# A change to a kernel

A Trainium2 kernel in raw Bass. Each change is traced through the code before it is run; then its result is given, and at the end why.

## The inputs

The reference program's inputs, by name, type and shape:

~~~text
x: float32 [16, 128, 128]
ctx_1024: float32 [16, 77, 128]
condB_pt: float32 [16]
condB_tau: float32 [16]
fside_BxS2_0: float32 [16, 77]
_lenS2: int32 [16]
L0_xcond_W_a: float32 [128, 128]
L0_xcond_W_c: float32 [128, 256]
L0_ffn_W1: float32 [8, 128, 512]
L0_ffn_b1: float32 [8, 512]
L0_ffn_W2: float32 [8, 512, 128]
L0_ffn_b2: float32 [8, 128]
L0_ffn_Wr: float32 [128, 8]
L0_ffn_br: float32 [8]
L0_ffn_gamma: float32 [128]
L0_ffn_beta: float32 [128]
L1_xcond_Wq: float32 [128, 128]
L1_xcond_bq: float32 [128]
L1_xcond_Wk: float32 [128, 128]
L1_xcond_bk: float32 [128]
L1_xcond_Wv: float32 [128, 128]
L1_xcond_bv: float32 [128]
L1_xcond_Wo: float32 [128, 128]
L1_xcond_bo: float32 [128]
L1_ffn_weight: float32 [128, 128]
L1_ffn_bias: float32 [128]
L2_xcond_Wq: float32 [128, 128]
L2_xcond_bq: float32 [128]
L2_xcond_Wk: float32 [128, 128]
L2_xcond_bk: float32 [128]
L2_xcond_Wv: float32 [128, 128]
L2_xcond_bv: float32 [128]
L2_xcond_Wo: float32 [128, 128]
L2_xcond_bo: float32 [128]
L2_ffn_W1: float32 [8, 128, 256]
L2_ffn_b1: float32 [8, 256]
L2_ffn_W3: float32 [8, 128, 256]
L2_ffn_b3: float32 [8, 256]
L2_ffn_W2: float32 [8, 256, 128]
L2_ffn_b2: float32 [8, 128]
L2_ffn_Wg: float32 [128, 8]
L2_ffn_bg: float32 [8]
L2_ffn_Wf: float32 [128, 128]
L2_ffn_bf: float32 [128]
L3_xcond_Wq: float32 [128, 128]
L3_xcond_bq: float32 [128]
L3_xcond_Wk: float32 [128, 128]
L3_xcond_bk: float32 [128]
L3_xcond_Wv: float32 [128, 128]
L3_xcond_bv: float32 [128]
L3_xcond_Wo: float32 [128, 128]
L3_xcond_bo: float32 [128]
L3_ffn_Wr: float32 [128, 4]
L3_ffn_br: float32 [4]
L3_ffn_We1: float32 [4, 128, 512]
L3_ffn_be1: float32 [4, 512]
L3_ffn_We2: float32 [4, 512, 128]
L3_ffn_be2: float32 [4, 128]
~~~

## The kernel

This version passes the check below. Parts that the changes do not touch are left out, as marked.

~~~python
from contextlib import ExitStack
import concourse.bass as bass
from concourse import mybir
F32 = mybir.dt.float32
BF16 = mybir.dt.bfloat16
I32 = mybir.dt.int32
U32 = mybir.dt.uint32
ACT = mybir.ActivationFunctionType
ALU = mybir.AluOpType
AX = mybir.AxisListType.X
NB = 16
T = 128
D = 128
# ... lines 14 to 16 left out
G = 4
NG = NB // G
Q4 = 4
F0 = 512
C0 = F0 // 128
# ... lines 22 to 26 left out
ROW_COUNTS = (("delta", NB), ("L0_ffn_b2", 8), ("L2_ffn_b2", 8), ("L3_ffn_be2", 4), ("L0_ffn_br", 1),
# ... lines 28 to 31 left out
ROW = {name: sum(n for _, n in ROW_COUNTS[:i]) for i, (name, _) in enumerate(ROW_COUNTS)}
NROWS = sum(n for _, n in ROW_COUNTS)
# ... lines 34 to 39 stand in the diff
        self.base, self.count, self.loop = 0, 0, None
    def link(self, instruction):
        self.count += 1
        instruction.then_inc(self.semaphore, 1)
        self.engine.wait_ge(self.semaphore, self.base + self.count)
# ... lines 45 to 52 left out
        self.base, self.count = self.loop[0] + (t - lo) * per_step, 0
    def leave(self, hi):
        start, lo, per_step = self.loop
        assert self.count == per_step, self.count
        self.base, self.count, self.loop = start + (hi - lo) * per_step, 0, None
def after(engine, semaphore, value):
    if not isinstance(value, int) or value > 0:
        engine.wait_ge(semaphore, value)
# ... lines 61 to 70 left out
def spread(ap, axis, n):
    shape = list(ap.shape)
    return ap.unsqueeze(axis).broadcast_to(shape[:axis] + [n] + shape[axis:])
# ... lines 74 to 82 left out
        def _(pool):
            numbers = sorted(PHASE_SEMAPHORES)
            while numbers:
                n = 1
                while n < len(numbers) and numbers[n] == numbers[0] + n:
                    n += 1
                pool.sem_clear(range(numbers[0], numbers[0] + n))
                del numbers[:n]
    PHASE_SEMAPHORES.clear()
class Fp6:
    def __init__(self, sb, name, blocks):
        wide, narrow = [128, blocks, MX_BLOCK], [128, blocks]
        self.x = sb(name, wide)
        self.step, self.near, self.off = sb(name + "_step", wide), sb(name + "_near", wide), sb(name + "_off", wide)
        self.scale, self.inverse = sb(name + "_scale", narrow), sb(name + "_inverse", narrow)
# ... lines 98 to 119 left out
def allocate(nc, ctx):
    r = Resident()
    def sb(name, shape, dt=F32):
        return ctx.enter_context(nc.sbuf_tensor(name, shape, dt))
# ... lines 124 to 126 left out
    r.ident = sb("ident", [128, 128])
    r.ones128 = sb("ones128", [16, 128])
    r.ones3 = sb("ones3", [128, 128], BF16)
    r.bias3 = sb("bias3", [128, NROWS, 128], BF16)
    r.head_mask = sb("head_mask", [D, H])
    r.tau = sb("tau", [128, NB])
    r.hid_cols = sb("hid_cols", [128, NCOLS])
    r.half_exp = sb("half_exp", [128, 8])
    r.eps = sb("eps", [128, 8])
    r.iota8 = sb("iota8", [128, 8])
    r.turned = {}
    for L in (1, 2, 3):
# ... lines 139 to 155 left out
    r.L3_We2 = sb("L3_We2", [128, 4, C0, D])
    r.L3_Wr = sb("L3_Wr", [D, 4])
    r.gamma = sb("gamma", [128, D])
# ... lines 159 to 165 stand in the diff
    r.banks = ctx.enter_context(nc.psum_tensor("banks", [128, 8, 512], F32))
    r.bank = [r.banks[:, i, :] for i in range(8)]
# ... lines 168 to 170 left out
def setup(nc, r, a, masks, raw):
    with ExitStack() as ctx:
        def sb(name, shape, dt=F32):
            return ctx.enter_context(nc.sbuf_tensor(name, shape, dt))
        def sem(name):
            return signal(ctx, nc.semaphore(name))
# ... lines 177 to 191 left out
            def _(sp):
                sp.dma_start(r.ctx_rows[:, :, :], a["ctx_1024"].rearrange("b s d -> s b d")).then_inc(ctx_loaded, 16)
                sp.dma_start(wa_nat[:, :], a["L0_xcond_W_a"]).then_inc(wc_loaded, 16)
                sp.dma_start(wc_nat[:, :], a["L0_xcond_W_c"]).then_inc(wc_loaded, 16)
                for n, (c0, cn) in COL.items():
                    sp.dma_start(colstack[c0:c0 + cn, :], a[n].rearrange("e (c p) -> (e c) p", p=128)).then_inc(col_loaded, 16)
                sp.dma_start(r.x[:, :, :], a["x"].rearrange("b t d -> t b d")).then_inc(x_loaded, 16)
                sp.wait_ge(x_loaded, 16)
# ... lines 200 to 266 left out
class Norm:
    def __init__(self, nc, ctx, name, n, r, buffers=1):
        self.nc, self.n, self.r, self.buffers = nc, n, r, buffers
        self.stats = ctx.enter_context(nc.sbuf_tensor(name + "_stats", [128, buffers, n, 6], F32))
        self.moments = ctx.enter_context(nc.sbuf_tensor(name + "_moments", [128, buffers, n, 2], F32))
# ... lines 272 to 275 left out
        self.rstd_ready = signal(ctx, nc.semaphore(name + "_rstd_ready"))
    def take_moments(self, order, p, tiles):
        for k, x in enumerate(tiles):
            ins = self.nc.vector.bn_stats(self.stats[:, p, k, :], x)
        order.settle(ins)
        for k in range(self.n):
            ins = self.nc.vector.bn_aggr(self.moments[:, p, k, :], self.stats[:, p, k, :])
        ins.then_inc(self.moments_ready, 1)
    def take_rstd(self, pool, p, i):
# ... lines 285 to 287 left out
        self.nc.gpsimd.tensor_tensor(self.rstd[:, p, :], self.var_eps[:, p, :], self.r.half_exp[:, 0:self.n], ALU.pow).then_inc(self.rstd_ready, 1)
    def apply(self, p, outs, tiles):
        for k, (o, x) in enumerate(zip(outs, tiles)):
            ins = self.nc.vector.tensor_scalar(o, x, self.moments[:, p, k, 0:1], self.rstd[:, p, k:k + 1], ALU.subtract, ALU.mult)
        return ins
class Masks:
    def __init__(self, nc, ctx):
        def sb(name, shape, dt=F32):
            return ctx.enter_context(nc.sbuf_tensor("mask_" + name, shape, dt))
        self.keep, self.neg, self.gauss = sb("keep", [128, NB, S]), sb("neg", [128, NB, S]), sb("gauss", [128, NB, S])
        self.idx_i, self.idx = sb("idx_i", [128, S], I32), sb("idx", [128, S])
        self.start, self.end, self.len_f = sb("start", [128, NB]), sb("end", [128, NB]), sb("len_f", [128, NB])
        self.p_t, self.len_i = sb("p_t", [128, NB]), sb("len_i", [128, NB], I32)
class Raw:
    def __init__(self, nc, ctx):
        def sb(name, shape, dt=F32):
            return ctx.enter_context(nc.sbuf_tensor("raw_" + name, shape, dt))
        self.qkv = sb("qkv", [D, 9, D])
        self.wo = sb("wo", [D, 3, D])
        self.wo_perm = sb("wo_perm", [D, 3, 4, 4, DH])
        self.rows = sb("rows", [NROWS, 128])
        self.rest = [sb(f"rest{k}", [NROWS, 128]) for k in range(2)]
# ... lines 310 to 381 stand in the diff
            return ctx.enter_context(nc.sbuf_tensor("wa_" + name, shape, dt))
        def two(name, shape):
            return [sb(f"{name}{p}", shape) for p in range(2)]
        def sem(name):
            return signal(ctx, nc.semaphore("wa_" + name))
        norm = Norm(nc, ctx, "wa_norm", G, r, buffers=2)
        xn, xnT = sb("xn", [T, G, D]), two("xnT", [D, G, T])
        keys = two("keys", [D, G, S])
        probs, pT = two("probs", [T, G, S]), sb("pT", [S, G, T])
        mx, total, rtotal = sb("mx", [T, G]), sb("total", [T, G]), sb("rtotal", [T, G])
        context, upd = sb("context", [D, G, T]), sb("upd", [T, G, D])
        order_s = sem("dve_order")
        xn_ready, front_psum, keys_ready, scores_psum = sem("xn_ready"), sem("front_psum"), sem("keys_ready"), sem("scores_psum")
# ... lines 395 to 399 left out
        b_xnT, b_keys, b_scores, b_pT, b_context = r.bank[0:5]
        b_out = r.bank[5:7]
# ... lines 402 to 404 left out
        def tiles(n):
            return slice(n * G, n * G + G)
        with nc.Block() as block:
# ... lines 408 to 443 left out
            def _(pool):
                g_ = nc.gpsimd
                order = Chain(g_, pool_order_s)
                for n in range(NG):
                    norm.take_rstd(pool, n % 2, n)
                    if n == 1:
                        nc.gpsimd.memset(r.bias3[:, :, :].rearrange("p n w -> p (n w)").bitcast(U32), 0)
                        pool.wait_ge(rows_loaded, 16 * len(ROW_COUNTS))
                        parts, rest = raw.parts, raw.rest
# ... lines 453 to 456 left out
                        g_.tensor_copy(parts[:, 2, :], rest[1][:, :]).then_inc(parts_made, 1)
                pool.wait_ge(w_loaded, 16 * 12)
                for L in range(3):
                    g_.tensor_copy(raw.wo_perm[:, L, :, :, :], raw.wo[:, L, :].rearrange("p (g j e) -> p j g e", g=4, j=4))
                link = order.link
                link(g_.memset(r.earlier[:, :], 1.0))
                g_.affine_select(out=r.earlier[:, :], in_=r.earlier[:, :], compare_op=ALU.is_gt, fill=0.0, base=0,
# ... lines 464 to 472 stand in the diff
            def _(dve):
                order = Chain(nc.vector, order_s, sem("settled"))
                link, v = order.link, nc.vector
                for t in STEPS:
                    n = t + 1
                    if group(n):
                        dve.wait_ge(norm.rstd_ready, n + 1)
                        after(dve, front_psum, n)
                        norm.apply(n % 2, [xn[:, k, :] for k in range(G)], [r.x[:, n * G + k, :] for k in range(G)]).then_inc(xn_ready, 1)
                    n = t
                    if group(n):
# ... lines 484 to 490 left out
                        v.tensor_tensor(p[:, :, :], p[:, :, :], spread(mx[:, :], 2, S), ALU.subtract).then_inc(shifted, 1)
# ... lines 492 to 538 left out
            def _(pe):
                m = nc.tensor
                for t in STEPS:
# ... lines 542 to 569 left out
                    if group(n):
                        pe.wait_ge(xn_ready, n + 1)
# ... lines 572 to 574 left out
                        m.matmul(b_keys[:, 0:G * S], r.WaT[:, :], r.ctx_cols[:, tiles(n), :], start=True, stop=True).then_inc(front_psum, 1)
                    n = t - 1
                    if group(n):
                        pe.wait_ge(context_ready, n + 1)
                        for k in range(G):
# ... lines 580 to 586 stand in the diff
        def several(n, name, shape):
            return [sb(f"{name}{p}", shape) for p in range(n)]
        def sem(name):
            return signal(ctx, nc.semaphore(f"at{L}_" + name))
        Wq, Wk, Wv, Wo = (r.turned[f"{n}{L}"] for n in ("Wq", "Wk", "Wv", "Wo"))
        norm = Norm(nc, ctx, f"at{L}_norm", G, r, buffers=2)
        kT, v_nat, tau_bq = sb("kT", [D, NB, S]), sb("v_nat", [S, NB, D]), sb("tau_bq", [D, NB])
        xn, xnT, qT = several(2, "xn", [T, D]), several(2, "xnT", [D, T]), several(2, "qT", [D, T])
# ... lines 595 to 598 left out
        mx, total, rtotal = sb("mx", [T, H]), sb("total", [T, H]), several(2, "rtotal", [T, H])
# ... lines 600 to 606 left out
        xn_ready, front_psum, front_taken = sem("xn_ready"), sem("front_psum"), sem("front_taken")
# ... lines 608 to 616 left out
        def bias(row):
            return r.bias3[:, ROW[f"L{L}_xcond_{row}"], :]
# ... lines 619 to 624 stand in the diff
                for p in range(2):
# ... lines 626 to 628 left out
                for t in STEPS:
                    n = t - 1
                    if valid(n):
                        pool.wait_ge(rtotal_ready, n + 1)
                        e = exps[n % EB]
                        p_.tensor_tensor(e[:, :, :], e[:, :, :], spread(rtotal[n % 2][:, :], 2, S), ALU.mult).then_inc(probs_ready, 1)
                    n = t + 3
                    if valid(n):
                        pool.wait_ge(kT_ready, 1)
                        after(pool, scores_psum, n - 1)
                        p_.tensor_tensor(k_wide[n % 2][:, :, :], spread(kT[:, n, :], 1, Q4), spread(r.mask4[:, :], 2, S),
                                         ALU.mult).then_inc(k_wide_ready, 1)
# ... lines 641 to 656 left out
            def _(dve):
                v = nc.vector
                order = Chain(nc.vector, order_s, sem("settled"))
                def moments(i):
                    after(dve, xn_ready, 4 * (i - 1))
                    norm.take_moments(order, i % 2, [r.x[:, n, :] for n in range(i * G, i * G + G)])
# ... lines 663 to 823 left out
        def sb(name, shape, dt=F32):
            return ctx.enter_context(nc.sbuf_tensor("rf_" + name, shape, dt))
        def two(name, shape):
            return [sb(f"{name}{p}", shape) for p in range(2)]
        def sem(name):
            return signal(ctx, nc.semaphore("rf_" + name))
        E, K = 8, 2
        xn = sb("xn_all", [T, NB, D])
        w1 = two("w1_", [D, K, F0])
        norm = Norm(nc, ctx, "rf_norm", G, r, buffers=NG)
        means, mean_of = sb("means", [D, NB]), sb("mean_of", [T, 1])
        logits, p_all, best, which = sb("logits", [NB, E]), sb("p_all", [NB, E]), sb("best", [NB, E]), sb("which", [NB, E], U32)
# ... lines 836 to 839 left out
        expert = sb("expert", [128, NB, K], I32)
        onehot, picked = sb("onehot", [128, NB * K, E]), sb("picked", [128, NB * K, C0, E])
        b1 = sb("b1", [128, NB * K, C0])
        xc, xnT = two("xc", [T, D]), two("xnT", [D, T])
        hidden = [[sb(f"hidden{p}{k}", [128, C0, T]) for k in range(K)] for p in range(2)]
        y, part = two("y", [T, D]), sb("part", [T, D])
        norm2 = Norm(nc, ctx, "rf_norm2", 1, r, buffers=2)
        order_s, order2_s = sem("dve_order"), sem("dve_order2")
        xn_all_ready, means_psum, means_ready, logits_psum = sem("xn_all_ready"), sem("means_psum"), sem("means_ready"), sem("logits_psum")
# ... lines 849 to 851 left out
        xc_ready, xnT_psum, xnT_ready = sem("xc_ready"), sem("xnT_psum"), sem("xnT_ready")
        hidden_psum, hidden_ready, out_psum, y_ready, x_done = sem("hidden_psum"), sem("hidden_ready"), sem("out_psum"), sem("y_ready"), sem("x_done")
        z_ready = sem("z_ready")
        b_small, b_xnT, b_out = r.bank[0], r.bank[0], (r.bank[5], r.bank[6])
# ... lines 856 to 890 left out
                def moments(i):
                    norm.take_moments(order, i, [r.x[:, n, :] for n in range(i * G, i * G + G)])
# ... lines 893 to 1048 left out
        def sb(name, shape, dt=F32):
            return ctx.enter_context(nc.sbuf_tensor("ql_" + name, shape, dt))
        def sem(name):
            return signal(ctx, nc.semaphore("ql_" + name))
        NBL = D // MX_BLOCK
        norm = Norm(nc, ctx, "ql_norm", G, r, buffers=2)
# ... lines 1055 to 1115 left out
            def _(act):
                s = nc.scalar
                act.wait_ge(wdT_psum, 1)
                s.activation(wdT[:, :], b_wd[:, 0:D], ACT.Copy).then_inc(wdT_ready, 1)
                for n in range(NG):
                    act.wait_ge(xdT_psum, n + 1)
                    after(act, y_psum, n)
                    s.activation(xdT[:, :, :], b_xdT[:, :], ACT.Copy).then_inc(xdT_ready, 1)
# ... lines 1124 to 1139 left out
def gated_ffn(nc, r):
    with ExitStack() as ctx:
        def sb(name, shape, dt=F32):
            return ctx.enter_context(nc.sbuf_tensor("gf_" + name, shape, dt))
        def two(name, shape):
            return [sb(f"{name}{p}", shape) for p in range(2)]
        def sem(name):
            return signal(ctx, nc.semaphore("gf_" + name))
        E, C = 8, 2
        U = E * C
        norm = Norm(nc, ctx, "gf_norm", G, r)
        xn, xnT = sb("xn", [T, G, D]), sb("xnT", [D, G, T])
        logits, p_all, mx, total, rtotal = sb("logits", [T, G, E]), sb("p_all", [T, G, E]), sb("mx", [T, G]), sb("total", [T, G]), sb("rtotal", [T, G])
        best, which, which_f = sb("best", [T, G, E]), sb("which", [T, G, E], U32), sb("which_f", [T, G, 2])
        hit, gate = [sb(f"hit{k}", [T, G, E]) for k in range(2)], sb("gate", [T, G, E])
# ... lines 1155 to 1158 left out
        xn_ready, xnT_psum, xnT_ready, logits_psum, shifted, exps_ready = sem("xn_ready"), sem("xnT_psum"), sem("xnT_ready"), sem("logits_psum"), sem("shifted"), sem("exps_ready")
        h13_psum, h3_ready, u_ready, hidden_ready = sem("h13_psum"), sem("h3_ready"), sem("u_ready"), sem("hidden_ready")
        out_psum, mixed_in, mixedT_psum, mixedT_ready, y_psum, x_done = sem("out_psum"), sem("mixed_in"), sem("mixedT_psum"), sem("mixedT_ready"), sem("y_psum"), sem("x_done")
        b_h1, b_h3, b_out = r.bank[0:2], r.bank[2:4], r.bank[4:6]
        b_xnT, b_small = r.bank[6], r.bank[7]
        c1, _ = COL["L2_ffn_b1"]
        c3, _ = COL["L2_ffn_b3"]
        with nc.Block() as block:
            @block.gpsimd
            def _(pool):
                with pool.Fori(0, NG, 1) as g:
                    norm.take_rstd(pool, 0, g)
# ... lines 1171 to 1298 left out
            def _(pe):
                m = nc.tensor
                tokens = xnT[:, :, :].rearrange("p g t -> p (g t)")
                def turn_xn(g):
                    pe.wait_ge(xn_ready, g + 1)
                    after(pe, mixedT_ready, g - 1)
                    for k in range(G):
                        last = m.transpose(b_xnT[:, T * k:T * k + T], xn[:, k, :], r.ident[:, :])
                    last.then_inc(xnT_psum, 1)
                def logit(g):
                    pe.wait_ge(xnT_ready, g + 1)
                    after(pe, shifted, g)
                    for k in range(G):
                        last = m.matmul(b_small[:, E * k:E * k + E], xnT[:, k, :], r.L2_Wg[:, :], start=True, stop=True)
                    last.then_inc(logits_psum, 1)
# ... lines 1314 to 1361 left out
                group(NG - 1, last=True)
                turn_mixed(NG - 1)
                final(NG - 1)
def switch_ffn(nc, r, out):
# ... lines 1366 to 1431 stand in the diff
            def _(dve):
# ... lines 1433 to 1504 stand in the diff
                m = nc.tensor
# ... lines 1506 to 1533 stand in the diff
                        after(pe, hidden_ready, s)
                        for c in range(C):
                            last = m.matmul(b_h[(s + 1) % 2][:, T * c:T * c + T], w1[(s + 1) % 2][:, 128 * c:128 * c + 128], rowsT[(s + 1) % 2][:, :],
                                            start=True, stop=True)
                        last.then_inc(h_psum, 1)
                    n = s + 2
# ... lines 1540 to 1548 stand in the diff
                        for c in range(C):
                            last = m.matmul(b_out[s % 2][:, 0:D], hidden[s % 2][:, c, :], r.L3_We2[:, chosen, c, :], start=False, stop=(c == C - 1))
                        last.then_inc(out_psum, 1)
def build(nc, a, out):
    with ExitStack() as ctx:
# ... lines 1554 to 1559 left out
                window_attention(nc, r, masks, raw, a)
            routed_ffn(nc, r, raw)
# ... lines 1562 to 1568 stand in the diff
_INS = ['x', 'ctx_1024', 'condB_pt', 'condB_tau', 'fside_BxS2_0', '_lenS2', 'L0_xcond_W_a', 'L0_xcond_W_c',
        'L0_ffn_W1', 'L0_ffn_b1', 'L0_ffn_W2', 'L0_ffn_b2', 'L0_ffn_Wr', 'L0_ffn_br', 'L0_ffn_gamma', 'L0_ffn_beta',
# ... lines 1571 to 1591 left out
~~~

## The check

Each version is built for the chip and then run in the instruction-level simulator with its race detector on. The run must end, and the outputs must be finite and agree with the reference within bounds. A version can fail by a data race, a semaphore race, a deadlock, NaN or inf, wrong values, a read of memory that it has not written, or a refusal by the build. The simulator fills memory that was never written with NaN and refuses most reads of bytes that still belong to an earlier tile. The race detector takes semaphore waits and drains, with what follows from them, as order. Queue order serves between TensorE's matmuls and transposes, except in the row-tile case below; on another engine it does not order a compute instruction's write after an earlier compute instruction's read, whatever the distance. It also counts as data races, when nothing orders them, two engines on one PSUM bank and 32-partition quadrant, reads included; two matmuls from different row tiles of one tiling mode into one bank and quadrant; and two Pool instructions in which different Q7 cores both read or both write the same 16 partitions, the cores being counted from each operand's start partition. A wait on an engine's compute instruction covers its earlier compute instructions. Most reads of SBUF or PSUM bytes last written under another tensor's name are refused, padding included.

## Change 1, to the kernel above

~~~diff
--- before.py
+++ after.py
@@ -34,6 +34,8 @@
 COL = {"L0_ffn_b1": (0, 32), "L2_ffn_b1": (32, 16), "L2_ffn_b3": (48, 16), "L3_ffn_be1": (64, 16)}
 NCOLS = 80
 FFN0_LOADS, BIG_LOADS = 9, 7
+SF_WIDTH, SF_ROWS = 2 * 128 + 2, 9 * 1024
+BLANK = 1.0e6
 class Chain:
     def __init__(self, engine, semaphore, settled=None):
         self.engine, self.semaphore, self.settled = engine, semaphore, settled
@@ -159,7 +161,9 @@
     r.beta = sb("beta", [128, D])
     r.mask4 = sb("mask4", [D, 4])
     r.earlier, r.iota128 = sb("earlier", [128, 128], BF16), sb("iota128", [128, 128])
-    r.lane, r.code, r.tile_rows = sb("lane", [128, 1]), sb("code", [128, 2 * NB]), sb("tile_rows", [128, NB])
+    r.lane = sb("lane", [128, 1])
+    r.blank = sb("blank", [128, SF_WIDTH])
+    r.sf_scratch = nc.dram_tensor("sf_scratch", (SF_ROWS, SF_WIDTH), F32, kind="Internal").ap()
     r.count_i = sb("count_i", [128, 128], I32)
     r.ones_rows = sb("ones_rows", [128, 128], BF16)
     r.delta3 = sb("delta3", [128, NB, S], BF16)
@@ -310,72 +314,68 @@
         self.parts = sb("parts", [NROWS, 3, 128], BF16)
         self.bias_dram = nc.dram_tensor("bias_parts", (3, NROWS, 128), BF16, kind="Internal").ap()
 class Dispatch:
-    def __init__(self, nc, ctx, name, r, E, K, slots):
-        self.nc, self.r, self.E, self.K, self.slots = nc, r, E, K, slots
+    def __init__(self, nc, ctx, name, r, scratch, E, K, width, block):
+        self.nc, self.r, self.scratch, self.E, self.K, self.width, self.block = nc, r, scratch, E, K, width, block
+        self.slots = slots = (NB * T * K + E * (block - 1)) // block
+        self.parts = NB * T // block
         def sb(n, shape, dt=F32):
             return ctx.enter_context(nc.sbuf_tensor(f"{name}_{n}", shape, dt))
-        A = NB * K
-        self.hit = sb("hit", [T, K, NB, E])
-        self.taken = sb("taken", [T, NB + 1, E], BF16)
-        self.over, self.tiles = sb("over", [T, E, NB]), sb("tiles", [T, E])
-        self.run, self.start = sb("run", [T, 2, E + 4]), sb("start", [T, E])
-        self.where, self.places = sb("where", [T, NB, E]), sb("places", [T, K, NB, E])
-        self.pos, self.pos_i = sb("pos", [T, A]), sb("pos_i", [T, A], I32)
-        self.slot_i, self.slot, self.row = sb("slot_i", [T, A], I32), sb("slot", [T, A]), sb("row", [T, A])
-        self.row_hot = sb("row_hot", [T, A, 128], BF16)
-        self.slot_hot, self.value = sb("slot_hot", [T, A, slots], BF16), sb("value", [T, A, 2, slots], BF16)
-        self.later, self.expert_f, self.expert = sb("later", [T, slots, E]), sb("expert_f", [T, slots]), sb("expert", [T, slots], I32)
-        self.token, self.empty = sb("token", [128, slots]), sb("empty", [128, slots])
-        self.source, self.target = sb("source", [128, slots], I32), sb("target", [128, slots], I32)
-    def clear(self, v):
-        v.memset(self.taken[:, NB:NB + 1, :], 0.0)
-        return v.memset(self.run[:, :, :], 0.0)
-    def count(self, m, b_rank):
-        E = self.E
-        out = b_rank[:, 0:(NB + 1) * E].rearrange("p (b e) -> p b e", e=E)
-        m.matmul(out, self.r.earlier[:, :], self.taken[:, :, :], start=True, stop=False, skip_group_check=True)
+        self.rows = sb("rows", [T, NB, width])
+        self.hit, self.taken = sb("hit", [T, K, NB, E]), sb("taken", [T, NB, E], BF16)
+        self.where, self.places = sb("where", [T, G, E]), sb("places", [T, K, G, E])
+        self.pos, self.pos_i = sb("pos", [T, K, NB]), sb("pos_i", [T, K, NB], I32)
+        self.base, self.limits, self.first = sb("base", [T, E]), sb("limits", [T, self.parts]), sb("first", [T, slots])
+        self.over, self.parts_of = sb("over", [T, E, self.parts]), sb("parts_of", [T, E])
+        self.run, self.start, self.jump = sb("run", [T, 2, 2 * E]), sb("start", [T, E]), sb("jump", [T, E])
+        self.later, self.jumps = sb("later", [T, slots, E - 1]), sb("jumps", [T, slots, E - 1])
+        self.expert_f, self.expert = sb("expert_f", [T, slots]), sb("expert", [T, slots], I32)
+        self.offset_f, self.offset = sb("offset_f", [T, slots]), sb("offset", [T, slots], I32)
+    def constants(self, v):
+        line = self.r.iota128
+        v.memset(self.run[:, :, :], 0.0)
+        v.tensor_scalar(self.base[:, :], line[:, 0:self.E], float(NB * T), None, ALU.mult)
+        v.tensor_scalar(self.limits[:, :], line[:, 0:self.parts], float(self.block), None, ALU.mult)
+        return v.tensor_scalar(self.first[:, :], line[:, 0:self.slots], float(self.block), None, ALU.mult)
+    def rank(self, m, bank, i):
+        E, lo = self.E, i * G
+        out = bank[:, 0:G * E].rearrange("p (b e) -> p b e", e=E)
+        m.matmul(out, self.r.earlier[:, :], self.taken[:, lo:lo + G, :], start=True, stop=False, skip_group_check=True)
+        for b in range(lo + G - 1):
+            to = max(b + 1 - lo, 0)
+            last = m.matmul(out[:, to:G, :], self.r.ones_rows[:, :], spread(self.taken[:, b, :], 1, G - to),
+                            start=False, stop=(b == lo + G - 2), skip_group_check=True)
+        return last
+    def total(self, m, bank):
         for b in range(NB):
-            last = m.matmul(out[:, b + 1:NB + 1, :], self.r.ones_rows[:, :], spread(self.taken[:, b, :], 1, NB - b),
-                            start=False, stop=(b == NB - 1), skip_group_check=True)
+            last = m.matmul(bank[:, 0:self.E], self.r.ones_rows[:, :], self.taken[:, b, :], start=(b == 0), stop=(b == NB - 1))
         return last
-    def take_starts(self, v, link, b_rank):
-        E, run = self.E, self.run
-        total = b_rank[:, NB * E:(NB + 1) * E]
-        link(v.tensor_tensor(self.over[:, :, :], spread(total, 2, NB), spread(self.r.tile_rows[:, :], 1, E), ALU.is_gt))
-        link(v.tensor_reduce(run[:, 0, 4:4 + E], self.over[:, :, :], AX, ALU.add))
+    def place(self, v, link, bank, i):
+        E, K, lo = self.E, self.K, i * G
+        rank = bank[:, 0:G * E].rearrange("p (b e) -> p b e", e=E)
+        link(v.tensor_tensor(self.where[:, :, :], rank, spread(self.base[:, :], 1, G), ALU.add))
+        link(v.tensor_tensor(self.places[:, :, :, :], self.hit[:, :, lo:lo + G, :], spread(self.where[:, :, :], 1, K), ALU.mult))
+        link(v.tensor_reduce(self.pos[:, :, lo:lo + G], self.places[:, :, :, :], AX, ALU.add))
+        return v.tensor_copy(self.pos_i[:, :, lo:lo + G], self.pos[:, :, lo:lo + G])
+    def scatter(self, g_, i, done):
+        for b in range(i * G, i * G + G):
+            for k in range(self.K):
+                g_.indirect_dma_start(self.scratch, bass.IndirectOffsetOnAxis(self.pos_i[:, k, b:b + 1], 0), self.rows[:, b, :], None).then_inc(done, 16)
+    def plan(self, v, link, bank):
+        E, n, run, r = self.E, self.slots, self.run, self.r
+        link(v.tensor_tensor(self.over[:, :, :], spread(bank[:, 0:E], 2, self.parts), spread(self.limits[:, :], 1, E), ALU.is_gt))
+        link(v.tensor_reduce(run[:, 0, E:2 * E], self.over[:, :, :], AX, ALU.add))
+        link(v.tensor_copy(self.parts_of[:, :], run[:, 0, E:2 * E]))
         now, step = 0, 1
-        link(v.tensor_copy(self.tiles[:, :], run[:, 0, 4:4 + E]))
         while step < E:
-            link(v.tensor_tensor(run[:, 1 - now, 4:4 + E], run[:, now, 4:4 + E], run[:, now, 4 - step:4 + E - step], ALU.add))
+            link(v.tensor_tensor(run[:, 1 - now, E:2 * E], run[:, now, E:2 * E], run[:, now, E - step:2 * E - step], ALU.add))
             now, step = 1 - now, 2 * step
-        return v.tensor_tensor(self.start[:, :], run[:, now, 4:4 + E], self.tiles[:, :], ALU.subtract)
-    def take_places(self, v, link, b_rank):
-        E, K = self.E, self.K
-        rank = b_rank[:, 0:NB * E].rearrange("p (b e) -> p b e", e=E)
-        link(v.scalar_tensor_tensor(self.where[:, :, :], spread(self.start[:, :], 1, NB), 128.0, rank, ALU.mult, ALU.add))
-        link(v.tensor_tensor(self.places[:, :, :, :], self.hit[:, :, :, :], spread(self.where[:, :, :], 1, K), ALU.mult))
-        link(v.tensor_reduce(self.pos[:, :].rearrange("p (k b) -> p k b", k=K), self.places[:, :, :, :], AX, ALU.add))
-        link(v.tensor_copy(self.pos_i[:, :], self.pos[:, :]))
-        link(v.tensor_scalar(self.slot_i[:, :], self.pos_i[:, :], 7, None, ALU.logical_shift_right))
-        link(v.tensor_copy(self.slot[:, :], self.slot_i[:, :]))
-        return v.scalar_tensor_tensor(self.row[:, :], self.slot[:, :], -128.0, self.pos[:, :], ALU.mult, ALU.add)
-    def mark_rows(self, v, lo, hi):
-        return v.tensor_tensor(self.row_hot[:, lo:hi, :], spread(self.row[:, lo:hi], 2, 128), spread(self.r.iota128[:, :], 1, hi - lo), ALU.is_equal)
-    def mark_slots(self, v, link):
-        A, n = NB * self.K, self.slots
-        link(v.tensor_tensor(self.slot_hot[:, :, :], spread(self.slot[:, :], 2, n), spread(self.r.iota128[:, 0:n], 1, A), ALU.is_equal))
-        v.tensor_scalar(self.value[:, :, 0, :], self.slot_hot[:, :, :], self.r.lane[:, 0:1], None, ALU.mult)
-        return v.tensor_tensor(self.value[:, :, 1, :], self.slot_hot[:, :, :], spread(self.r.code[:, 0:A], 2, n), ALU.mult)
-    def invert(self, m, b_table):
-        out = b_table[:, 0:2 * self.slots].rearrange("p (c s) -> p c s", c=2)
-        for a in range(NB * self.K):
-            last = m.matmul(out, self.row_hot[:, a, :], self.value[:, a, :, :], start=(a == 0), stop=(a == NB * self.K - 1))
-        return last
-    def take_experts(self, v, link):
-        E, n = self.E, self.slots
-        link(v.tensor_tensor(self.later[:, :, 1:E], spread(self.r.iota128[:, 0:n], 2, E - 1), spread(self.start[:, 1:E], 1, n), ALU.is_ge))
-        link(v.tensor_reduce(self.expert_f[:, :], self.later[:, :, 1:E], AX, ALU.add))
-        return v.tensor_copy(self.expert[:, :], self.expert_f[:, :])
+        v.tensor_scalar(self.jump[:, :], self.parts_of[:, :], -float(self.block), float(NB * T), ALU.mult, ALU.add)
+        link(v.tensor_tensor(self.start[:, :], run[:, now, E:2 * E], self.parts_of[:, :], ALU.subtract))
+        link(v.tensor_tensor(self.later[:, :, :], spread(r.iota128[:, 0:n], 2, E - 1), spread(self.start[:, 1:E], 1, n), ALU.is_ge))
+        v.tensor_reduce(self.expert_f[:, :], self.later[:, :, :], AX, ALU.add)
+        link(v.tensor_tensor(self.jumps[:, :, :], self.later[:, :, :], spread(self.jump[:, 0:E - 1], 1, n), ALU.mult))
+        link(v.tensor_reduce(self.offset_f[:, :], self.jumps[:, :, :], AX, ALU.add))
+        return v.tensor_tensor(self.offset[:, :], self.offset_f[:, :], self.first[:, :], ALU.add)
 def window_attention(nc, r, masks, raw, a):
     with ExitStack() as ctx:
         def sb(name, shape, dt=F32):
@@ -464,9 +464,7 @@
                                  pattern=[[1, 128]], channel_multiplier=-1)
                 link(g_.iota(r.count_i[:, :], [[1, 128]], base=0, channel_multiplier=0))
                 link(g_.tensor_copy(r.iota128[:, :], r.count_i[:, :]))
-                g_.tensor_scalar(r.tile_rows[:, :], r.iota128[:, 0:NB], 128.0, None, ALU.mult)
-                for k in range(2):
-                    g_.tensor_scalar(r.code[:, NB * k:NB * k + NB], r.iota128[:, 0:NB], 1.0 + 32.0 * k, None, ALU.add)
+                g_.memset(r.blank[:, :], BLANK)
                 link(g_.iota(r.count_i[:, 0:1], [[0, 1]], base=0, channel_multiplier=1))
                 g_.tensor_copy(r.lane[:, :], r.count_i[:, 0:1])
             @block.vector
@@ -580,7 +578,13 @@
                             last = m.matmul(b_out[n % 2][:, T * k:T * k + T], context[:, k, :], r.WcT[:, 0, :],
                                             start=False, stop=(k == G - 1), skip_group_check=True)
                         last.then_inc(out_psum, 1)
-def attention(nc, r, L):
+def blank_rows(sp, r, scratch, done):
+    n, width = scratch.shape[0] // 1024, scratch.shape[1]
+    for i in range(n):
+        part = scratch[1024 * i:1024 * i + 1024, :].rearrange("(p q) w -> p q w", q=8)
+        sp.dma_start(part, spread(r.blank[:, 0:width], 1, 8)).then_inc(done, 16)
+    sp.wait_ge(done, 16 * n)
+def attention(nc, r, L, blanks=None):
     with ExitStack() as ctx:
         def sb(name, shape, dt=F32):
             return ctx.enter_context(nc.sbuf_tensor(f"at{L}_" + name, shape, dt))
@@ -619,6 +623,11 @@
         def fronts(t):
             return max(0, t + 4)
         with nc.Block() as block:
+            if blanks is not None:
+                blanked = sem("blanked")
+                @block.sync
+                def _(sp):
+                    blank_rows(sp, r, blanks, blanked)
             @block.gpsimd
             def _(pool):
                 p_ = nc.gpsimd
@@ -1366,66 +1375,63 @@
     with ExitStack() as ctx:
         def sb(name, shape, dt=F32):
             return ctx.enter_context(nc.sbuf_tensor("sf_" + name, shape, dt))
-        def several(n, name, shape):
-            return [sb(f"{name}{p}", shape) for p in range(n)]
+        def several(n, name, shape, dt=F32):
+            return [sb(f"{name}{p}", shape, dt) for p in range(n)]
         def sem(name):
             return signal(ctx, nc.semaphore("sf_" + name))
-        E, C = 4, C0
-        SLOTS = (NB * T + E * 127) // 128
-        DEPTH = 4
+        E, C, DEPTH = 4, C0, 5
         norm = Norm(nc, ctx, "sf_norm", G, r, buffers=NG)
-        sort = Dispatch(nc, ctx, "sf_sort", r, E, 1, SLOTS)
-        xn, xnT = sb("xn", [T, NB, D]), several(2, "xnT", [D, G, T])
+        sort = Dispatch(nc, ctx, "sf_sort", r, r.sf_scratch, E, 1, SF_WIDTH, T)
+        SLOTS = sort.slots
+        xnT = several(2, "xnT", [D, G, T])
         logits = sb("logits", [T, NB, 8])
         best, which, which_f = sb("best", [T, NB, 8]), sb("which", [T, NB, 8], U32), sb("which_f", [T, NB])
-        rows, rowsT = several(DEPTH, "rows", [T, 2, D]), several(2, "rowsT", [D, T])
+        chosen_hot, picked, be1 = sb("chosen_hot", [128, SLOTS, E]), sb("picked", [128, SLOTS, C, E]), sb("be1", [128, SLOTS, C])
+        rows, rowsT = several(DEPTH, "rows", [T, SF_WIDTH]), several(2, "rowsT", [D, T])
         w1, hidden = several(2, "w1_", [D, F0]), several(2, "hidden", [128, C, T])
-        total = several(2, "total", [T, D])
-        pool_rows = nc.dram_tensor("sf_pool_rows", (NB * T, 2, D), F32, kind="Internal").ap()
+        total, target = several(2, "total", [T, D]), several(2, "target", [T, 1], I32)
         out_rows = out.rearrange("b t d -> (b t) d")
         order_s = sem("dve_order")
-        xn_ready, xnT_psum, xnT_ready, logits_psum = sem("xn_ready"), sem("xnT_psum"), sem("xnT_ready"), sem("logits_psum")
-        cleared, taken_ready, rank_psum, marked, table_psum, table_ready = sem("cleared"), sem("taken_ready"), sem("rank_psum"), sem("marked"), sem("table_psum"), sem("table_ready")
-        pooled = sem("pooled")
+        xn_ready, x_copied, xnT_psum, xnT_ready, logits_psum = sem("xn_ready"), sem("x_copied"), sem("xnT_psum"), sem("xnT_ready"), sem("logits_psum")
+        logits_taken, taken_ready, rank_psum, placed = sem("logits_taken"), sem("taken_ready"), sem("rank_psum"), sem("placed")
+        total_psum, planned, scattered, be1_ready = sem("total_psum"), sem("planned"), sem("scattered"), sem("be1_ready")
         fetched = [sem(f"fetched{p}") for p in range(DEPTH)]
         w1_ready, rowsT_psum, rowsT_ready, h_psum, hidden_ready = sem("w1_ready"), sem("rowsT_psum"), sem("rowsT_ready"), sem("h_psum"), sem("hidden_ready")
         out_psum, total_ready = sem("out_psum"), sem("total_ready")
         stored = [sem(f"stored{p}") for p in range(2)]
-        b_xnT, b_h, b_out = r.bank[0:2], r.bank[2:4], r.bank[4:6]
-        b_small, b_rank = r.bank[6], r.bank[7]
-        b_rowsT = r.bank[0:2]
-        b_table = r.bank[6]
+        b_xnT, b_logits, b_rank, b_total = r.bank[0:2], r.bank[2:4], r.bank[4:6], r.bank[6]
+        b_rowsT, b_h, b_out = r.bank[0:2], r.bank[2:4], r.bank[4:6]
         c1, _ = COL["L3_ffn_be1"]
         def slot(s):
             return 0 <= s < SLOTS
+        def tiles(i):
+            return range(i * G, i * G + G)
+        def four(i):
+            return slice(i * G, i * G + G)
         with nc.Block() as block:
             @block.sync
             def _(sp):
-                xs = pool_rows.rearrange("(b t) c d -> t b c d", b=NB)
-                sp.dma_start(xs[:, :, 1, :], r.x[:, :, :]).then_inc(pooled, 16)
-                for i in range(NG):
-                    sp.wait_ge(xn_ready, i + 1)
-                    four = slice(i * G, i * G + G)
-                    sp.dma_start(xs[:, four, 0, :], xn[:, four, :]).then_inc(pooled, 16)
-                sp.wait_ge(pooled, 16 * (NG + 1))
+                sp.wait_ge(planned, 1)
+                sp.wait_ge(scattered, 16 * NB)
+                for s in range(SLOTS):
+                    at = sp.value_load(sort.offset[0:1, s:s + 1], min_val=0, max_val=SF_ROWS - T)
+                    after(sp, total_ready, s - DEPTH + 1)
+                    sp.dma_start(rows[s % DEPTH][:, :], r.sf_scratch[bass.ds(at, T), :]).then_inc(fetched[s % DEPTH], 16)
+                for p in range(DEPTH):
+                    sp.wait_ge(fetched[p], 16 * ((SLOTS + DEPTH - 1 - p) // DEPTH))
             @block.gpsimd
             def _(pool):
                 g_ = nc.gpsimd
                 for i in range(NG):
                     norm.take_rstd(pool, i, i)
-                pool.wait_ge(pooled, 16 * (NG + 1))
-                pool.wait_ge(table_ready, 1)
-                def fetch(s):
-                    after(pool, total_ready, s - DEPTH + 1)
-                    g_.indirect_dma_start(rows[s % DEPTH][:, :, :].rearrange("p c d -> p (c d)"), None, pool_rows.rearrange("n c d -> n (c d)"),
-                                          bass.IndirectOffsetOnAxis(sort.source[:, s:s + 1], 0)).then_inc(fetched[s % DEPTH], 16)
-                for s in range(-DEPTH, SLOTS):
-                    if slot(s):
-                        pool.wait_ge(total_ready, s + 1)
-                        g_.indirect_dma_start(out_rows, bass.IndirectOffsetOnAxis(sort.target[:, s:s + 1], 0), total[s % 2][:, :], None,
-                                              bounds_check=NB * T - 1, oob_is_err=False).then_inc(stored[s % 2], 16)
-                    if slot(s + DEPTH):
-                        fetch(s + DEPTH)
+                for i in range(NG):
+                    pool.wait_ge(x_copied, i + 1)
+                    pool.wait_ge(placed, i + 1)
+                    sort.scatter(g_, i, scattered)
+                for s in range(SLOTS):
+                    pool.wait_ge(total_ready, s + 1)
+                    g_.indirect_dma_start(out_rows, bass.IndirectOffsetOnAxis(target[s % 2][:, 0:1], 0), total[s % 2][:, :], None,
+                                          bounds_check=NB * T - 1, oob_is_err=False).then_inc(stored[s % 2], 16)
                 for p in range(2):
                     pool.wait_ge(stored[p], 16 * ((SLOTS + 1 - p) // 2))
             @block.vector
@@ -1433,72 +1439,89 @@
                 v = nc.vector
                 order = Chain(nc.vector, order_s, sem("settled"))
                 link = order.link
-                sort.clear(v)
-                link(v.memset(logits[:, :, :], -3.0e38))
+                v.memset(logits[:, :, :], -3.0e38)
+                v.tensor_scalar(sort.rows[:, :, 2 * D], r.iota128[:, 0:NB], float(T), r.lane[:, 0:1], ALU.mult, ALU.add)
+                link(sort.constants(v))
                 def moments(i):
-                    norm.take_moments(order, i, [r.x[:, n, :] for n in range(i * G, i * G + G)])
+                    norm.take_moments(order, i, [r.x[:, n, :] for n in tiles(i)])
+                def normalise(i):
+                    dve.wait_ge(norm.rstd_ready, i + 1)
+                    norm.apply(i, [sort.rows[:, n, 0:D] for n in tiles(i)], [r.x[:, n, :] for n in tiles(i)]).then_inc(xn_ready, 1)
+                def choose(i):
+                    dve.wait_ge(logits_psum, i + 1)
+                    v.tensor_copy(logits[:, four(i), 0:E], b_logits[i % 2][:, 0:G * E].rearrange("p (b e) -> p b e", e=E)).then_inc(logits_taken, 1)
+                    dve.wait_ge(logits_taken, i + 1)
+                    for n in tiles(i):
+                        last = v.max(best[:, n, :], logits[:, n, :])
+                    link(last)
+                    for n in tiles(i):
+                        last = v.max_index(which[:, n, :], best[:, n, :], logits[:, n, :])
+                    link(last)
+                    link(v.tensor_copy(which_f[:, four(i)], which[:, four(i), 0]))
+                    link(v.tensor_tensor(sort.hit[:, 0, four(i), :], spread(which_f[:, four(i)], 2, E), spread(r.iota8[:, 0:E], 1, G), ALU.is_equal))
+                    v.tensor_copy(sort.taken[:, four(i), :], sort.hit[:, 0, four(i), :]).then_inc(taken_ready, 1)
+                def place(i):
+                    dve.wait_ge(rank_psum, i + 1)
+                    after(dve, placed, i)
+                    sort.place(v, link, b_rank[i % 2], i).then_inc(placed, 1)
                 moments(0)
-                for i in range(NG):
-                    if i + 1 < NG:
-                        moments(i + 1)
-                    tiles = range(i * G, i * G + G)
-                    dve.wait_ge(norm.rstd_ready, i + 1)
-                    norm.apply(i, [xn[:, n, :] for n in tiles], [r.x[:, n, :] for n in tiles]).then_inc(xn_ready, 1)
-                dve.wait_ge(logits_psum, 1)
-                link(v.tensor_copy(logits[:, :, 0:E], b_small[:, 0:NB * E].rearrange("p (b e) -> p b e", e=E)))
-                for n in range(NB):
-                    last = v.max(best[:, n, :], logits[:, n, :])
+                moments(1)
+                normalise(0)
+                moments(2)
+                normalise(1)
+                choose(0)
+                moments(3)
+                normalise(2)
+                place(0)
+                choose(1)
+                normalise(3)
+                place(1)
+                choose(2)
+                place(2)
+                choose(3)
+                place(3)
+                dve.wait_ge(total_psum, 1)
+                link(sort.plan(v, link, b_total))
+                v.tensor_copy(sort.expert[:, :], sort.expert_f[:, :]).then_inc(planned, 1)
+                link(v.tensor_tensor(chosen_hot[:, :, :], spread(sort.expert_f[:, :], 2, E), spread(r.iota8[:, 0:E], 1, SLOTS), ALU.is_equal))
+                cols = r.hid_cols[:, c1:c1 + E * C].rearrange("p (e c) -> p c e", c=C)
+                for c in range(C):
+                    last = v.tensor_tensor(picked[:, :, c, :], chosen_hot[:, :, :], spread(cols[:, c, :], 1, SLOTS), ALU.mult)
                 link(last)
-                for n in range(NB):
-                    last = v.max_index(which[:, n, :], best[:, n, :], logits[:, n, :])
-                link(last)
-                link(v.tensor_copy(which_f[:, :], which[:, :, 0]))
-                link(v.tensor_tensor(sort.hit[:, 0, :, :], spread(which_f[:, :], 2, E), spread(r.iota8[:, 0:E], 1, NB), ALU.is_equal))
-                v.tensor_copy(sort.taken[:, 0:NB, :], sort.hit[:, 0, :, :]).then_inc(taken_ready, 1)
-                dve.wait_ge(rank_psum, 1)
-                link(sort.take_starts(v, link, b_rank))
-                link(sort.take_places(v, link, b_rank))
-                link(sort.mark_slots(v, link))
-                sort.mark_rows(v, 0, NB).then_inc(marked, 1)
-                link(sort.take_experts(v, link))
-                dve.wait_ge(table_psum, 1)
-                lane, code = b_table[:, 0:SLOTS], b_table[:, SLOTS:2 * SLOTS]
-                link(v.tensor_copy(sort.token[:, :], lane))
-                v.tensor_scalar(sort.empty[:, :], code, 0.0, 8192.0, ALU.is_equal, ALU.mult)
-                link(v.scalar_tensor_tensor(sort.token[:, :], code, 128.0, sort.token[:, :], ALU.mult, ALU.add))
-                link(v.scalar_tensor_tensor(sort.token[:, :], sort.token[:, :], -128.0, sort.empty[:, :], ALU.add, ALU.add))
-                v.tensor_copy(sort.target[:, :], sort.token[:, :])
-                v.tensor_scalar(sort.source[:, :], sort.token[:, :], float(NB * T - 1), None, ALU.min).then_inc(table_ready, 1)
+                v.tensor_reduce(be1[:, :, :], picked[:, :, :, :], AX, ALU.add).then_inc(be1_ready, 1)
+                dve.wait_ge(planned, 1)
                 for s in range(-2, SLOTS):
                     if slot(s + 2):
                         chosen = dve.value_load(sort.expert[0:1, s + 2:s + 3], min_val=0, max_val=E - 1)
                         after(dve, h_psum, s + 1)
                         v.tensor_copy(w1[s % 2][:, :], r.L3_We1[:, chosen, :]).then_inc(w1_ready, 1)
                     if slot(s):
+                        row = rows[s % DEPTH]
                         dve.wait_ge(out_psum, s + 1)
                         dve.wait_ge(fetched[s % DEPTH], 16 * (s // DEPTH + 1))
                         after(dve, stored[s % 2], 16 * (s // 2))
-                        v.tensor_tensor(total[s % 2][:, :], b_out[s % 2][:, 0:D], rows[s % DEPTH][:, 1, :], ALU.add).then_inc(total_ready, 1)
+                        v.tensor_copy(target[s % 2][:, :], row[:, 2 * D:2 * D + 1])
+                        v.tensor_tensor(total[s % 2][:, :], b_out[s % 2][:, 0:D], row[:, D:2 * D], ALU.add).then_inc(total_ready, 1)
             @block.scalar
             def _(act):
                 s_ = nc.scalar
                 for i in range(NG):
+                    s_.activation(sort.rows[:, four(i), D:2 * D], r.x[:, four(i), :], ACT.Copy).then_inc(x_copied, 1)
                     act.wait_ge(xnT_psum, i + 1)
-                    after(act, logits_psum, 0)
+                    after(act, logits_psum, i - 1)
                     s_.activation(xnT[i % 2][:, :, :], b_xnT[i % 2][:, :], ACT.Copy).then_inc(xnT_ready, 1)
-                act.wait_ge(table_ready, 1)
+                act.wait_ge(be1_ready, 1)
                 for s in range(-2, SLOTS):
                     if slot(s + 2):
                         act.wait_ge(rowsT_psum, s + 3)
                         after(act, h_psum, s + 1)
                         s_.activation(rowsT[s % 2][:, :], b_rowsT[s % 2][:, 0:T], ACT.Copy).then_inc(rowsT_ready, 1)
                     if slot(s + 1):
-                        chosen = act.value_load(sort.expert[0:1, s + 1:s + 2], min_val=0, max_val=E - 1)
                         act.wait_ge(h_psum, s + 2)
                         after(act, out_psum, s)
                         for c in range(C):
                             last = s_.activation(hidden[(s + 1) % 2][:, c, :], b_h[(s + 1) % 2][:, T * c:T * c + T], ACT.Relu,
-                                                 bias=r.hid_cols[:, bass.ds(chosen * C + (c1 + c), 1)])
+                                                 bias=be1[:, s + 1, c:c + 1])
                         last.then_inc(hidden_ready, 1)
             @block.tensor
             def _(pe):
@@ -1506,28 +1529,38 @@
                 def turn_xn(i):
                     pe.wait_ge(xn_ready, i + 1)
                     after(pe, xnT_ready, i - 1)
-                    for k in range(G):
-                        last = m.transpose(b_xnT[i % 2][:, T * k:T * k + T], xn[:, i * G + k, :], r.ident[:, :])
+                    for k, n in enumerate(tiles(i)):
+                        last = m.transpose(b_xnT[i % 2][:, T * k:T * k + T], sort.rows[:, n, 0:D], r.ident[:, :])
                     last.then_inc(xnT_psum, 1)
                 def logit(i):
+                    after(pe, logits_taken, i - 1)
+                    o = b_logits[i % 2]
+                    m.matmul(o[:, 0:G * E], r.ones3[:, :], spread(r.bias3[:, ROW["L3_ffn_br"], 0:E], 1, G), start=True, stop=False, skip_group_check=True)
                     pe.wait_ge(xnT_ready, i + 1)
                     for k in range(G):
-                        n = i * G + k
-                        last = m.matmul(b_small[:, E * n:E * n + E], xnT[i % 2][:, k, :], r.L3_Wr[:, :], start=False, stop=(n == NB - 1), skip_group_check=True)
-                    return last
-                m.matmul(b_small[:, 0:NB * E], r.ones3[:, :], spread(r.bias3[:, ROW["L3_ffn_br"], 0:E], 1, NB), start=True, stop=False, skip_group_check=True)
+                        last = m.matmul(o[:, E * k:E * k + E], xnT[i % 2][:, k, :], r.L3_Wr[:, :], start=False, stop=(k == G - 1), skip_group_check=True)
+                    last.then_inc(logits_psum, 1)
+                def rank(i):
+                    pe.wait_ge(taken_ready, i + 1)
+                    after(pe, placed, i - 1)
+                    sort.rank(m, b_rank[i % 2], i).then_inc(rank_psum, 1)
                 turn_xn(0)
-                for i in range(NG):
-                    if i + 1 < NG:
-                        turn_xn(i + 1)
-                    last = logit(i)
-                last.then_inc(logits_psum, 1)
-                pe.wait_ge(taken_ready, 1)
-                sort.count(m, b_rank).then_inc(rank_psum, 1)
-                pe.wait_ge(marked, 1)
-                sort.invert(m, b_table).then_inc(table_psum, 1)
-                pe.wait_ge(table_ready, 1)
+                logit(0)
+                turn_xn(1)
+                logit(1)
+                turn_xn(2)
+                rank(0)
+                logit(2)
+                turn_xn(3)
+                rank(1)
+                logit(3)
+                rank(2)
+                rank(3)
+                sort.total(m, b_total).then_inc(total_psum, 1)
+                pe.wait_ge(planned, 1)
                 for s in range(-2, SLOTS):
+                    if slot(s):
+                        chosen = pe.value_load(sort.expert[0:1, s:s + 1], min_val=0, max_val=E - 1)
                     if slot(s + 1):
                         pe.wait_ge(rowsT_ready, s + 2)
                         pe.wait_ge(w1_ready, s + 2)
@@ -1540,9 +1573,10 @@
                     if slot(n):
                         pe.wait_ge(fetched[n % DEPTH], 16 * (n // DEPTH + 1))
                         after(pe, rowsT_ready, n - 1)
-                        m.transpose(b_rowsT[n % 2][:, 0:T], rows[n % DEPTH][:, 0, :], r.ident[:, :]).then_inc(rowsT_psum, 1)
+                        m.transpose(b_rowsT[n % 2][:, 0:T], rows[n % DEPTH][:, 0:D], r.ident[:, :]).then_inc(rowsT_psum, 1)
                     if slot(s):
-                        chosen = pe.value_load(sort.expert[0:1, s:s + 1], min_val=0, max_val=E - 1)
+                        if s < 2:
+                            pe.wait_ge(placed, NG)
                         after(pe, total_ready, s - 1)
                         m.matmul(b_out[s % 2][:, 0:D], r.ones3[:, :], r.bias3[:, ROW["L3_ffn_be2"] + chosen, :], start=True, stop=False)
                         pe.wait_ge(hidden_ready, s + 1)
@@ -1562,7 +1596,7 @@
         attention(nc, r, 1)
         clear_semaphores(nc)
         quantized_linear(nc, r)
-        attention(nc, r, 2)
+        attention(nc, r, 2, blanks=r.sf_scratch)
         gated_ffn(nc, r)
         attention(nc, r, 3)
         switch_ffn(nc, r, out)
~~~

### Trace

1. Hunks in order.
- Constants `SF_WIDTH` = 2*128+2 = 258, `SF_ROWS` = 9216, `BLANK` = 1.0e6.
- `allocate`: `code` and `tile_rows` go. `r.blank` [128, 258] and DRAM `r.sf_scratch` [9216, 258] arrive.
- `Dispatch` is rewritten: `rows` [T, 16, 258], `taken`, `where`, `places`, `pos_i`, `base`, `run`, `jump`, `offset` and others.
- `window_attention`: pool memsets `r.blank`.
- `blank_rows`, and a sync block with semaphore `blanked` in `attention(…, 2)`.
- `switch_ffn`: SP fetches slots from the scratch, pool scatters rows. DVE runs moments/normalise/choose/place/plan, ACT copies x into the rows, and PE runs logit/rank/total. Banks are 0-1 xnT/rowsT, 2-3 logits/h, 4-5 rank/out, 6 total.

2. Blanking. `n` = 9216 // 1024 = 9. Each DMA writes `(p q) w -> p q w` with q=8, so 128*8 = 1024 rows of 258. The source is `spread(r.blank[:, 0:width], 1, 8)`, a source repeat, which a DMA may have. `sp.wait_ge(done, 16 * n)` waits for all 144. `g_.memset(r.blank[:, :], BLANK)` fills all 258 columns two phases earlier. Is the scratch blank before the scatters? The block ends after the wait, and two further phases precede `switch_ffn`.

3. Slot arithmetic. `slots` = (2048 + 4*127)//128 = 2556//128 = 19, `parts` = 16. The base of expert e is 2048e. The offset of slot s is 128s + sum of `2048 - 128*parts_of` over the experts before it. With every token in expert 3, start[3]=0 and slot 18 gives 6144+2304 = 8448, ending at 8576, under 9216. `max_val=SF_ROWS - T` = 9088 holds.

4. Prefix sum. `run[:, :, :]` is zeroed, [T, 2, 8]. Step 1 reads columns 3:7 and step 2 reads 2:6; the zero half supplies the shift. Each is linked. `jump` is written unlinked, but the linked `start` and `later` stand before `jumps` reads it. `expert_f` is likewise covered by two links before its copy. No missing order here.

5. Rank for i=1: lo=4, b runs 0..6, `to` = 0,0,0,0,1,2,3, stop at b=6. The first matmul with `start=True` covers all 16 columns, and later ones add onto subsets. For i=0, b runs 0..2 with `to` = 1,2,3. Counts are right. `total` uses bank 6 alone.

6. Does the schedule deadlock? DVE: normalise(0), normalise(1), choose(0), normalise(2), place(0). PE: logit(0), turn_xn(1), logit(1), turn_xn(2) needing `xn_ready` 3, then rank(0). DVE issues normalise(2) before waiting on `rank_psum` 1. Then choose(1) needs logit(1), already issued. place(1) needs rank(1), behind turn_xn(3), whose `xn_ready` 4 comes from normalise(3) before place(1). rank(2) needs `taken_ready` 3 from choose(2), before place(2), and `placed` 1. rank(3) needs `placed` 2 and `taken_ready` 4 from choose(3), both before place(3). It runs through.

7. Banks on reuse. rank(2) overwrites bank 4 after `placed` >= 1, so place(0) has read it. logit(2) overwrites bank 2 after `logits_taken` 1. In the slot loop, `b_h` shares banks 2-3 with logits; `planned` follows choose(3). `b_rowsT` shares 0-1, where ACT's last reads lie behind `xnT_ready` 4, awaited by logit(3). `b_out` shares 4-5 with rank: `if s < 2: pe.wait_ge(placed, NG)` closes that.

8. Fetch ring. For s=5, SP waits `total_ready` >= 1, so `rows[0]` is consumed by `total`, which itself waited `out_psum` 1 and thus the transpose. Final counts: p=0..3 get (23-p)//5 = 4 and p=4 gets 3, summing to 19. `target` is rewritten only after `stored[s % 2]` reaches 16*(s//2), so pool has finished with both buffers.

9. New operand: who writes `sort.rows` before `scatter` reads it? `g_.indirect_dma_start(self.scratch, …, self.rows[:, b, :], None)` reads whole rows, columns 0..257, as the scratch is 258 wide. Writers:
- `norm.apply(i, [sort.rows[:, n, 0:D] …])`: columns 0..127.
- `s_.activation(sort.rows[:, four(i), D:2 * D], …)`: columns 128..255.
- `v.tensor_scalar(sort.rows[:, :, 2 * D], …)`: column 256 only, since an integer index takes one column.
Column 257 remains. Does `constants` fill it? It writes `run`, `base`, `limits` and `first` only. `v.memset(logits…)` touches another tensor. `place` writes `where`, `places`, `pos`, `pos_i`. No line of `Dispatch` or `switch_ffn` writes column 2D+1, and both are printed in full.

10. Does `r.blank` or the blanking of the scratch cover it? No. That fills `sf_scratch` in DRAM, while the scatter's source is the SBUF tensor `sf_sort_rows`. Its last 4 bytes per row hold either nothing or bytes left by earlier phases' tensors under other names. Both kinds of read are refused, padding included. The first scatter, i=0, b=0, k=0, reads [128, 258] and meets it on every schedule.

11. Is anything earlier wrong? Scatter waits: `x_copied` 1, `placed` 1; `placed` from DVE covers normalise and the token column. `scattered` gets 16 DMAs, 256, equal to `16 * NB`. Destination rows are unique per expert and rank. Blank target 1e6 exceeds 2047 and is skipped by `bounds_check`. An SBUF total cannot be formed from the printed lines.

12. Weighing. Order, banks and index arithmetic close. The one fault found is column 257 of `sort.rows`, read by the first scatter and written by nothing, certain on every schedule. The forecast is a refused read of unwritten or foreign bytes in `switch_ffn`. An unseen space limit is the main alternative.

Verdict before the run: it reads memory that it has not written, or goes out of bounds (chance of passing: 7 in 100).

### Result

The version read memory that it had not written, or went out of bounds.

~~~text
RuntimeError: Attempt to read data for sbuf tensor sf_sort_rows (id: 278) accessed memory that's potentially conflicting with
  - at3_kT (line 590, 
~~~

## Trying a fix

Step 9 found it: column 257 of `sort.rows`, the refused `sf_sort_rows`, has no writer, so its bytes still count under `at3_kT`. The message is cut after that name. A DVE memset of this column, ahead of every `placed` increment, supplies the write and keeps `SF_WIDTH`.

~~~diff
--- before.py
+++ after.py
@@ -1441,4 +1441,5 @@
                 link = order.link
                 v.memset(logits[:, :, :], -3.0e38)
+                v.memset(sort.rows[:, :, 2 * D + 1], 0.0)
                 v.tensor_scalar(sort.rows[:, :, 2 * D], r.iota128[:, 0:NB], float(T), r.lane[:, 0:1], ALU.mult, ALU.add)
                 link(sort.constants(v))
~~~

All 258 columns now have a writer, and the pool's wait on `placed` covers the memset, an earlier DVE instruction. The column overlaps no other write and no later line uses its value. No space or semaphore count changes. The remaining risk is a fault behind the first scatter, in the dynamic fetches, the slot loop or the final stores, which this run never reached; the traced order and arithmetic there hold, so passing is likely. Chance of passing: 82 in 100.

The patched version passed the check.

The run confirms that `sort.rows` lacked a write of column 257; the patched version was not run on a chip. The memset cures the fault: whole rows are defined before `scatter` reads them. It gives up no overlap that the change set out to have and keeps `SF_WIDTH`, at the price of one more DVE instruction. Widening the token write to columns 256 and 257 would be another place.

## Why change 1 failed

The deciding rule is the check's own: most reads of SBUF or PSUM bytes last written under another tensor's name are refused, padding included, and the scatter's read of `sort.rows` is one of them. Before the change `pool_rows` was [2048, 2, D], and both halves were filled in full from `r.x` and `xn`, so no spare column existed.

On a chip, by the code, the stale word would travel to the scratch and back into `rows[s % DEPTH]`. There only columns `0:D`, `D:2 * D` and `2 * D:2 * D + 1` are used, so no result depends on it. Only the checker objects (not run on a chip).

The trace in hindsight. Step 9 decided it by listing the writers of `sort.rows`; step 10 named the right refusal.

Step 2 says that `r.blank` is filled "two phases earlier", which is false. `window_attention` is followed by `routed_ffn`, attention 1 and `quantized_linear` before attention 2, so it is four phases earlier. The conclusion there stands. Step 4 also undercounts: three links, not two, stand between the write of `expert_f` and its copy (`jumps`, `offset_f` and the one around `sort.plan`), which leaves its conclusion unchanged.

Step 10 left open whether the bytes held nothing or an earlier tensor's data; the message settles it as the latter. The space doubt in step 12 is settled as well: the failing version got as far as a read in the simulator, and the patched version, which allocates nothing more, passed. That pass also supports steps 5 to 8 in the simulator.

To carry over. When a change packs several fields into one row and a DMA moves whole rows, add up the columns each writer fills against the row width, since a single padding column that nobody writes is still read.
